# A change to a kernel

A Trainium2 kernel in Tile for eight cores. Each change is traced through the code before it is run; then its result is given, and at the end why.

## The inputs

From the reference program:

~~~python
kernel_name = 'mk_decoder_postln_d1_seqx_r4_eae3f8'
~~~

The reference program's inputs, by name, type and shape, before any split over the cores:

~~~text
x: bfloat16 [64, 128, 256]
ctx_768: bfloat16 [64, 128, 192]
L0_attn_time_decay: bfloat16 [256]
L0_attn_time_first: bfloat16 [256]
L0_attn_Wk: bfloat16 [256, 256]
L0_attn_Wv: bfloat16 [256, 256]
L0_attn_Wr: bfloat16 [256, 256]
L0_attn_Wo: bfloat16 [256, 256]
L0_attn_ln_gamma: bfloat16 [256]
L0_attn_ln_beta: bfloat16 [256]
L0_xattn_Wq: bfloat16 [256, 512]
L0_xattn_Wk: bfloat16 [192, 512]
L0_xattn_Wv: bfloat16 [192, 512]
L0_xattn_Wout: bfloat16 [512, 256]
L0_xattn_bout: bfloat16 [256]
L0_ffn_group_centroids: bfloat16 [8, 256]
L0_ffn_expert_centroids: bfloat16 [32, 256]
L0_ffn_bias: bfloat16 [32]
L0_ffn_wg: bfloat16 [32, 256, 512]
L0_ffn_wu: bfloat16 [32, 256, 512]
L0_ffn_wd: bfloat16 [32, 512, 256]
L0_ffn_sg: bfloat16 [256, 512]
L0_ffn_su: bfloat16 [256, 512]
L0_ffn_sd: bfloat16 [512, 256]
~~~

## The kernel

This version passes the check below. Parts that the changes do not touch are left out, as marked.

~~~python
import numpy as np
import concourse.bass as bass
import concourse.tile as tile
from concourse import mybir
from concourse.masks import make_identity
from concourse.libnrt import ArmIdentity, get_dma_mask_from_physical
F32 = mybir.dt.float32
BF = mybir.dt.bfloat16
I32 = mybir.dt.int32
U32 = mybir.dt.uint32
ALU = mybir.AluOpType
ACT = mybir.ActivationFunctionType
AX = mybir.AxisListType
NT = 8
D = 256
E = 32
CAP = 1280
LCAP = 1024
MAIN = 256
ROW = 132
OOB = 1 << 20
NP, NP3 = 5, 4
RELOAD = (1, 2, 4, 5, 7, 8, 1)
ENG = mybir.EngineType
def input_shard_spec():
    return {}
def kernel(tc, ins, outs):
# ... lines 28 to 30 left out
    xbuf = nc.dram_tensor("xbuf_rows", [E * LCAP, ROW], F32)
    ybuf = nc.dram_tensor("ybuf_rows", [NT * 128 * 4, D], BF)
    with tc.sbuf_pool(name="const", bufs=1) as cp, \
# ... lines 34 to 42 left out
        wgd = ins["L0_ffn_wg"].rearrange("e (kb p) h -> p e kb h", p=128)
        wud = ins["L0_ffn_wu"].rearrange("e (kb p) h -> p e kb h", p=128)
        wdd = ins["L0_ffn_wd"].rearrange("e (kb p) h -> p e kb h", p=128)
        wslots = []
        def weight_slot(pool):
            k = len(wslots)
            wslots.append([pool.tile([128, 2, 2, 512], BF, name="wg%d" % k), pool.tile([128, 2, 2, 512], BF, name="wu%d" % k),
                           pool.tile([128, 2, 4, D], BF, name="wd%d" % k)])
        def load_pair(k, j):
            for t, w in zip(wslots[k], (wgd, wud, wdd)):
                nc.sync.dma_start(out=t[:], in_=w[:, 2 * j:2 * j + 2])
            return wslots[k]
        wpairs = []
        with tc.sbuf_pool(name='pha1', bufs=1, side="right") as ap, tc.sbuf_pool(name='pha2', bufs=3, side="right") as sp:
            a1_cm = tc.sbuf_pool(name='pha3', bufs=1)
            a1 = a1_cm.__enter__()
            x_sb = a1.tile([128, NT, D], BF, name="x_sb")
# ... lines 60 to 62 left out
            vraw = a1.tile([8, 128], BF, name="vraw")
# ... lines 64 to 66 left out
            for n in ("Wk", "Wv", "Wr", "Wo"):
                watt[n] = a1.tile([128, 2, D], BF, name="raw" + n)
                nc.scalar.dma_start(out=watt[n][:], in_=ins["L0_attn_" + n].rearrange("(db p) c -> p db c", p=128))
            ctx_sb = a1.tile([128, NT, 192], BF, name="ctx_sb")
            cv = ins["ctx_768"].rearrange("(i c) t d -> c t i d", c=8)
            nc.sync.dma_start(out=ctx_sb[:], in_=cv[bass.ds(pid_sp, 1)])
            wq = a1.tile([128, 2, 512], BF, name="wq")
            nc.sync.dma_start(out=wq[:], in_=ins["L0_xattn_Wq"].rearrange("(kb p) h -> p kb h", p=128))
            wkx = a1.tile([128, 2, 512], BF, name="wkx")
            wvx = a1.tile([128, 2, 512], BF, name="wvx")
# ... lines 77 to 79 left out
            wout = ap.tile([128, 4, D], BF, name="wout")
            nc.sync.dma_start(out=wout[:], in_=ins["L0_xattn_Wout"].rearrange("(kb p) h -> p kb h", p=128))
            bout = ap.tile([1, D], BF, name="bout")
            nc.sync.dma_start(out=bout[:], in_=ins["L0_xattn_bout"].rearrange("(o d) -> o d", o=1))
            cen = a1.tile([40, D], BF, name="cen")
            nc.sync.dma_start(out=cen[0:8, :], in_=ins["L0_ffn_group_centroids"][:, :])
            nc.sync.dma_start(out=cen[8:40, :], in_=ins["L0_ffn_expert_centroids"][:, :])
            ebias_b = ap.tile([128, E], BF, name="ebias_b")
            nc.sync.dma_start(out=ebias_b[:], in_=ins["L0_ffn_bias"].rearrange("(o d) -> o d", o=1).to_broadcast([128, E]))
            sg = cp.tile([128, 2, 512], BF, name="sg")
            su = cp.tile([128, 2, 512], BF, name="su")
            sd = cp.tile([128, 4, D], BF, name="sd")
# ... lines 92 to 94 left out
            nhalf = cp.tile([128, 8], F32, name="nhalf")
            nc.vector.memset(nhalf[:], -0.5)
            identb = cp.tile([128, 128], BF, name="identb")
            make_identity(nc, identb[:])
            identf = ap.tile([128, 128], F32, name="identf")
            make_identity(nc, identf[:])
            ut = ap.tile([128, 128], BF, name="ut")
            nc.gpsimd.memset(ut[:], 1.0)
            nc.gpsimd.affine_select(out=ut[:], in_=ut[:], compare_op=ALU.is_gt, fill=0.0, base=0,
                                    pattern=[[1, 128]], channel_multiplier=-1)
            ones128 = ap.tile([128, 128], BF, name="ones128")
            nc.vector.memset(ones128[:], 1.0)
            ebase = ap.tile([1, E], BF, name="ebase")
            nc.gpsimd.iota(ebase[:], pattern=[[LCAP, E]], base=0, channel_multiplier=0, allow_small_or_imprecise_dtypes=True)
            eidx = ap.tile([128, E], F32, name="eidx")
            nc.gpsimd.iota(eidx[:], pattern=[[1, E]], base=0, channel_multiplier=0, allow_small_or_imprecise_dtypes=True)
            dest = ap.tile([128, NT, 4], F32, name="dest")
            nc.gpsimd.iota(dest[:], pattern=[[512, NT], [1, 4]], base=0, channel_multiplier=4, allow_small_or_imprecise_dtypes=True)
            rowid = ap.tile([128, 8], F32, name="rowid")
            nc.gpsimd.iota(rowid[:], pattern=[[128, 8]], base=0, channel_multiplier=1, allow_small_or_imprecise_dtypes=True)
            zrow = a1.tile([128, 264], F32, name="zrow")
            nc.vector.memset(zrow[:], 0.0)
            ebias = ap.tile([128, E], F32, name="ebias")
            nc.gpsimd.tensor_copy(ebias[:], ebias_b[:])
            vps = psG.tile([128, 8], BF, name="gg")
            nc.tensor.transpose(vps[:], vraw[:], identb[0:8, 0:8])
            vf = a1.tile([128, 8], F32, name="vf")
            nc.scalar.copy(vf[:], vps[:])
            gamf, betf = vf[:, 4:6], vf[:, 6:8]
            sgv = a1.tile([128, 4], F32, name="sgv")
            nc.scalar.activation(sgv[:], vf[:, 0:4], ACT.Tanh, scale=0.5)
            tdf, tfh = sgv[:, 0:2], sgv[:, 2:4]
            nc.vector.tensor_scalar(tdf, tdf, 0.5, 0.5, ALU.mult, ALU.add)
            nc.vector.tensor_scalar(tfh, tfh, 0.25, 0.25, ALU.mult, ALU.add)
            epsv = cp.tile([128, 2], F32, name="epsv")
            nc.vector.memset(epsv[:, 0:1], 1e-5)
            nc.vector.memset(epsv[:, 1:2], 1e-37)
            selh = ap.tile([128, 4, 128], BF, name="selh")
            nc.vector.memset(selh[:], 0.0)
            for r in range(2):
                nc.gpsimd.affine_select(out=selh[64 * r:64 * r + 4], in_=selh[64 * r:64 * r + 4], compare_op=ALU.not_equal, fill=1.0, base=0,
                                        pattern=[[-1, 4], [0, 128]], channel_multiplier=1)
            nmxs = []
            for q in range(3):
                nmxs.append(ap.tile([128, 2, 64], BF, name="nmx%d" % q))
                nc.vector.memset(nmxs[q][:], 0.0)
            eye8 = a1.tile([32, 8, 8], F32, name="eye8")
            nc.gpsimd.memset(eye8[:], 0.0)
            nc.gpsimd.affine_select(out=eye8[:], in_=eye8[:], compare_op=ALU.not_equal, fill=1.0, base=0,
                                    pattern=[[1, 8], [-1, 8]], channel_multiplier=0)
            mine = ap.tile([32, 8], F32, name="mine")
            pid_v = nc.vector.partition_id()
            nc.vector.tensor_copy(mine[:], eye8[:, bass.ds(pid_v, 1), :].rearrange("p o c -> p (o c)"))
            one32 = ap.tile([32, 128], F32, name="one32")
            nc.vector.memset(one32[:], 1.0)
            zcol = a1.tile([128, 1], F32, name="zcol")
            nc.vector.memset(zcol[:], 0.0)
            Ed = a1.tile([128, 2, 128], F32, name="Ed")
            Fd = a1.tile([128, 2, 128], F32, name="Fd")
            for db in range(2):
                nc.vector.tensor_tensor_scan(Ed[:, db, :], tdf[:, db:db + 1].to_broadcast([128, 128]), zcol[:].to_broadcast([128, 128]), 0.5, ALU.mult, ALU.add)
                nc.vector.tensor_scalar(Fd[:, db, :], Ed[:, db, :], -1.0, tfh[:, db:db + 1], ALU.mult, ALU.add)
            reset = a1.tile([128, 4, 128], F32, name="reset")
            nc.vector.memset(reset[:], 1.0)
            nc.vector.memset(reset[:, :, 0:1], 0.0)
            yz = ybuf[:, :].rearrange("(q p r) d -> q p (r d)", p=128, r=8)
            xz = xbuf[:, :].rearrange("(e q p r) w -> q p e (r w)", e=E, p=128, q=LCAP // MAIN)
            for e in range(0, E, 4):
                nc.sync.dma_start(out=xz[0][:, e:e + 4], in_=zrow[:].unsqueeze(1).to_broadcast([128, 4, 264]))
            for q in range(4):
                nc.sync.dma_start(out=yz[q].rearrange("p (r d) -> p r d", r=4), in_=zrow[:, 0:256].bitcast(BF).unsqueeze(1).to_broadcast([128, 4, 512]))
            for j in range(NP):
                weight_slot(wp)
                wpairs.append(load_pair(j, j))
            wT = {}
            for n in ("Wk", "Wv", "Wr", "Wo"):
                wT[n] = a1.tile([128, 2, D], BF, name=n + "T")
                pt = psG.tile([128, 2, D], BF, name="gg")
# ... lines 173 to 176 left out
            cenf = a1.tile([40, D], F32, name="cenf")
            cjunk = a1.tile([40, D], BF, name="cjunk")
            css = a1.tile([40, 1], F32, name="css")
            nc.vector.tensor_copy(cenf[:], cen[:])
            nc.scalar.activation(cjunk[:], cenf[:], ACT.Square, accum_out=css[:])
            nc.vector.tensor_scalar(css[:], css[:], 1e-24, None, ALU.max)
            nc.gpsimd.tensor_tensor(css[:], css[:], nhalf[0:40, 0:1], ALU.pow)
            nc.vector.tensor_scalar(cenf[:], cenf[:], css[:], None, ALU.mult)
            cT = ap.tile([128, 2, 40], F32, name="cT")
            pc = psG.tile([128, 2, 40], F32, name="gg")
# ... lines 187 to 189 left out
            x1 = cp.tile([128, NT, D], F32, name="x1")
            x2 = cp.tile([128, NT, D], F32, name="x2")
            x2Tb = cp.tile([128, 2, NT * 128], BF, name="x2Tb")
            v_all = ap.tile([128, NT, 8, 65], BF, name="v_all")
            nc.gpsimd.memset(v_all[:, :, :, 64:65], 1.0)
            selacc = ap.tile([128, NT + 1, E], BF, name="selacc")
            nc.vector.memset(selacc[:, 0, :], 0.0)
            cnt_sb = ap.tile([128, NT], F32, name="cnt_sb")
            nc.vector.memset(cnt_sb[:], 0.0)
            scatters = []
            def ln_stats(src, n, tag):
                st = sp.tile([128, n, 6], F32, name=tag + "st")
                mv = sp.tile([128, n, 2], F32, name=tag + "mv")
                for j in range(n):
                    nc.vector.bn_stats(st[:, j, :], src[j])
                    nc.vector.bn_aggr(mv[:, j, :], st[:, j, :])
                rs = sp.tile([128, n], F32, name=tag + "rs")
                nc.vector.tensor_scalar(rs[:], mv[:, :, 1], 1e-5, None, ALU.add)
                nc.gpsimd.tensor_tensor(rs[:], rs[:], nhalf[:, 0:n], ALU.pow)
                return mv, rs
            def stage1(g):
                tl = (2 * g, 2 * g + 1)
                pool, tag = (psT, "tt") if g == 1 else (psG, "gg")
                xn = a1.tile([128, 2, D], BF, name="xn", bufs=2)
# ... lines 214 to 217 left out
                else:
                    nb1 = sp.tile([128, 2], F32, name="l1nb")
# ... lines 220 to 222 left out
                xnT = a1.tile([128, 2, 256], BF, name="xnT", bufs=2)
                pt = pool.tile([128, 2, 256], BF, name=tag)
# ... lines 225 to 229 left out
                for n in ("Wk", "Wv", "Wr"):
                    ps[n] = pool.tile([128, 2, 256], F32, name=tag)
# ... lines 232 to 234 left out
                    if n == "Wk":
                        ksb = a1.tile([128, 512], F32, name="ksb", bufs=2)
                        nc.scalar.copy(ksb[:], ps[n][:].rearrange("p a b -> p (a b)"))
                    if n == "Wv":
                        kv = a1.tile([128, 512], F32, name="kv", bufs=2)
                        nc.vector.tensor_tensor(kv[:], ksb[:], ps[n][:].rearrange("p a b -> p (a b)"), ALU.mult)
                th = a1.tile([128, 512], BF, name="th", bufs=2)
                nc.scalar.activation(th[:], ps["Wr"][:].rearrange("p a b -> p (a b)"), ACT.Tanh, scale=0.5)
                def seg(t):
                    return t[:].rearrange("p (a j b) -> p a j b", a=2, j=2)
                def rows2(t):
                    return t[:].unsqueeze(2).to_broadcast([128, 2, 2, 128])
                nc.vector.tensor_tensor(seg(ksb), seg(kv), rows2(Ed), ALU.mult)
                nc.gpsimd.tensor_tensor(seg(kv), seg(kv), rows2(Fd), ALU.mult)
                S = a1.tile([128, 512], F32, name="S", bufs=2)
# ... lines 250 to 252 left out
                oT = a1.tile([128, 2, 256], BF, name="oT", bufs=2)
                nc.vector.scalar_tensor_tensor(oT[:].rearrange("p a b -> p (a b)"), th[:], 1.0, S[:], ALU.add, ALU.mult)
                pa = pool.tile([128, 2, D], F32, name=tag)
# ... lines 256 to 260 left out
                nb = sp.tile([128, 2], F32, name="l2nb")
                nc.vector.scalar_tensor_tensor(nb[:], mv[:, :, 0], -1.0, rs[:], ALU.mult, ALU.mult)
                x1b = a1.tile([128, 2, D], BF, name="x1b", bufs=2)
# ... lines 264 to 266 left out
            def proj_kv(g):
                tl = (2 * g, 2 * g + 1)
                pool, tag = (psM, "sc") if g < 2 else (psG, "gg")
                cxT = a1.tile([128, 2, 256], BF, name="cxT", bufs=2)
                pt = pool.tile([128, 2, 256], BF, name=tag)
# ... lines 272 to 276 left out
                kT = sp.tile([128, 4, 256], BF, name="kT")
                for h2 in range(2):
                    pk = pool.tile([128, 2, 256], F32, name=tag)
# ... lines 280 to 284 left out
                for j, i in enumerate(tl):
                    js = slice(j * 128, (j + 1) * 128)
                    pv = pool.tile([128, 512], F32, name=tag)
# ... lines 288 to 291 left out
            def proj_q(g, x1b):
                pool, tag = (psT, "tt") if g == 1 else (psG, "gg")
                x1T = a1.tile([128, 2, 256], BF, name="x1T", bufs=2)
                pt = pool.tile([128, 2, 256], BF, name=tag)
# ... lines 296 to 299 left out
                qT = sp.tile([128, 4, 256], BF, name="qT")
                for h2 in range(2):
                    pq = pool.tile([128, 2, 256], F32, name=tag)
# ... lines 303 to 308 left out
            T = {}
            def maxima(i, kT, qT, rs1):
                js = slice((i % 2) * 128, (i % 2 + 1) * 128)
                tt = psT.tile([128, 512], F32, name="tt")
                T[i] = dict(js=js, kT=kT, qT=qT, rs1=rs1[:, i % 2:i % 2 + 1], tt=tt)
                nmx = nmxs[i % 3]
                ss = [psM.tile([128, 4, 128], F32, name="sc") for _ in range(2)]
# ... lines 316 to 323 left out
                nmT = sp.tile([128, 128], BF, name="nmT")
                nc.vector.tensor_copy(nmT[:], pm)
                T[i]["nmT"] = nmT
            def expo(i):
                t = T[i]
                js, kT, qT = t["js"], t["kT"], t["qT"]
                pT = sp.tile([128, 2, 4, 128], BF, name="pT", bufs=2)
                ss = [psM.tile([128, 4, 128], F32, name="sc") for _ in range(2)]
# ... lines 332 to 341 left out
            def values_ln(i):
                t = T[i]
                tt, pT = t["tt"], t["pT"]
                ob = sp.tile([128, 8, 64], BF, name="ob", bufs=2)
                rl = sp.tile([128, 8], F32, name="rl")
                po = psP.tile([128, 7, 65], F32, name="po")
# ... lines 348 to 357 left out
                aT = sp.tile([128, 4, 128], BF, name="aT", bufs=2)
                nc.scalar.copy(aT[:].rearrange("p a b -> p (a b)"), pt)
                pa = psP.tile([128, D], F32, name="po")
# ... lines 361 to 363 left out
                x2p = sp.tile([128, D], F32, name="x2p", bufs=2)
                nc.vector.scalar_tensor_tensor(x2p[:], x1[:, i, :], t["rs1"], pa[:], ALU.mult, ALU.add)
                st = sp.tile([128, 6], F32, name="l3st")
                mv = sp.tile([128, 2], F32, name="l3mv")
                nc.vector.bn_stats(st[:], x2p[:])
                nc.vector.bn_aggr(mv[:], st[:])
                vp = sp.tile([128, 2], F32, name="vp")
                nc.vector.tensor_tensor(vp[:], mv[:, 1:2].to_broadcast([128, 2]), epsv[:], ALU.add)
                rp = sp.tile([128, 2], F32, name="rp")
                nc.gpsimd.tensor_tensor(rp[:], vp[:], nhalf[:, 0:2], ALU.pow)
                nb = sp.tile([128, 1], F32, name="l3nb")
                nc.vector.scalar_tensor_tensor(nb[:], mv[:, 0:1], -1.0, rp[:, 0:1], ALU.mult, ALU.mult)
                nc.scalar.activation(x2[:, i, :], x2p[:], ACT.Identity, scale=rp[:, 0:1], bias=nb[:])
                rows = sp.tile([128, 4, ROW], F32, name="rows")
                rb = rows[:].rearrange("p k w -> p (k w)").bitcast(BF).rearrange("p (k w) -> p k w", k=4)
                nc.scalar.activation(rb[:, :, 0:D], x2p[:].unsqueeze(1).to_broadcast([128, 4, D]), ACT.Identity, scale=rp[:, 0:1], bias=nb[:])
                rinv = sp.tile([128, 1], F32, name="rinv")
# ... lines 381 to 385 left out
                xTf = sp.tile([128, 2, 128], F32, name="xTf", bufs=2)
# ... lines 387 to 392 left out
            def route(i):
# ... lines 394 to 396 left out
                g8 = sp.tile([128, 8], F32, name="g8")
                nc.vector.max(g8[:], gsc[:, 0:8])
                gpen = sp.tile([128, 8], F32, name="gpen")
                nc.vector.tensor_scalar(gpen[:], gsc[:, 0:8], g8[:, 3:4], -1e9, ALU.is_lt, ALU.mult)
                es = sp.tile([128, E], F32, name="es")
# ... lines 402 to 404 left out
                t8 = sp.tile([128, 8], F32, name="t8")
                nc.vector.max(t8[:], es[:])
                i8 = sp.tile([128, 8], U32, name="i8")
                nc.vector.max_index(i8[:], t8[:], es[:])
                nt0 = sp.tile([128, 1], F32, name="nt0")
                nc.vector.tensor_scalar(nt0[:], t8[:, 0:1], -1.0, None, ALU.mult)
                ge = sp.tile([128, 4], F32, name="ge")
                gs = sp.tile([128, 1], F32, name="gs")
                nc.scalar.activation(ge[:], t8[:, 0:4], ACT.Exp, bias=nt0[:], accum_out=gs[:])
                nc.vector.reciprocal(gs[:], gs[:])
                f8 = sp.tile([128, 4], F32, name="f8")
                nc.vector.tensor_copy(f8[:], i8[:, 0:4])
                oh = sp.tile([128, 4, E], F32, name="oh", bufs=2)
                nc.vector.tensor_tensor(oh[:], eidx[:].unsqueeze(1).to_broadcast([128, 4, E]),
                                        f8[:].unsqueeze(2).to_broadcast([128, 4, E]), ALU.is_equal)
                sel = sp.tile([128, E], BF, name="sel")
# ... lines 421 to 431 left out
                slf = sp.tile([128, 4], F32, name="slf")
                nc.vector.tensor_reduce(slf[:], oh[:], AX.X, ALU.add)
                sli = sp.tile([128, 4], I32, name="sli")
# ... lines 435 to 445 left out
            def shared_up(g, hb, hT, slots):
                pg, pu = [sl[:].rearrange("p a b -> p (a b)") if not isinstance(sl, tuple) else sl[0].tile([128, 512], F32, name=sl[1])[:] for sl in slots]
                for p_, w_ in ((pg, sg), (pu, su)):
                    for kb in range(2):
                        nc.tensor.matmul(p_, w_[:, kb, hb * 128:(hb + 1) * 128], x2Tb[:, kb, g * 512:(g + 1) * 512], start=kb == 0, stop=kb == 1)
                sl = shp.tile([128, 512], BF, name="silu", bufs=2)
                nc.scalar.activation(sl[:], pg, ACT.Tanh, scale=0.5)
                return lambda: shared_gate(hb, hT, sl, pg, pu)
            def shared_gate(hb, hT, sl, pg, pu):
                gu = shp.tile([128, 512], F32, name="gu")
                nc.vector.scalar_tensor_tensor(gu[:], sl[:], 1.0, pg, ALU.add, ALU.mult)
                nc.vector.tensor_tensor(hT[:, hb, :], gu[:], pu, ALU.mult)
            def shared_down(g, j, hT, slot):
                i = 4 * g + j
                py = slot[0].tile([128, D], F32, name=slot[1])
                for hb in range(4):
                    nc.tensor.matmul(py[:], hT[:, hb, j * 128:(j + 1) * 128], sd[:, hb, :], start=hb == 0, stop=hb == 3)
                nc.vector.scalar_tensor_tensor(xs[:, i, :], py[:], 0.5, x2[:, i, :], ALU.mult, ALU.add)
            GG, TT, SC, PO = (psG, "gg"), (psT, "tt"), (psM, "sc"), (psP, "po")
            def shared_ffn(g):
                hT = shp.tile([128, 4, 512], BF, name="shT")
                for hb in range(4):
                    shared_up(g, hb, hT, (GG, GG))()
                for j in range(4):
                    shared_down(g, j, hT, GG)
            xs = x1
            G = {}
            def group(g):
                x1b, rs = stage1(g)
                qT = proj_q(g, x1b)
                G[g] = (proj_kv(g), qT, rs)
            group(0)
            group(1)
            for i in range(-1, NT):
# ... lines 480 to 491 left out
                if i == 1:
# ... lines 493 to 497 left out
                    for j in range(NP, NP + NP3):
                        weight_slot(wp3)
                        wpairs.append(load_pair(j, j))
            shared_ffn(0)
            xrv = xbuf[:, :].rearrange("(e r) w -> e r w", e=E)
            def load_rows(b):
                xr = (shp if b in (0, 1, 5, 6) else sp).tile([128, 4, 2, ROW], F32, name="xr", bufs=2 if b in (0, 1, 5, 6) else 3)
                for c in range(2):
                    nc.sync.dma_start(out=xr[:, :, c, :], in_=xrv[4 * b:4 * b + 4, c * 128:c * 128 + 128, :].rearrange("e p w -> p e w"))
                return xr
            xrs = [load_rows(b) for b in range(2)]
            cnt_all = ap.tile([128, 8, NT], F32, name="cnt_all")
            with tc.collective(replica_groups=[list(range(8))], shared_outs=[cnt_all[:]], sems=1) as cc:
                (recv,) = cc.sems
                cc.remote_dma_broadcast_einops(cnt_all[:], cnt_sb[:], remote_sem=recv, repeat="R p f -> S p R f")
                cc.wait_inc(recv, 16, acquire=[cnt_all[:]])
            psG_cm.__exit__(None, None, None)
            psM_cm.__exit__(None, None, None)
            psP_cm.__exit__(None, None, None)
            psT_cm.__exit__(None, None, None)
            psT_cm = tc.psum_pool(name="psX", bufs=2)
            psT = psT_cm.__enter__()
# ... lines 520 to 525 left out
            pus = [psU.tile([128, 2, MAIN], F32, name="pu%d" % h2) for h2 in range(2)]
            ms_cm = tc.manual_schedule(engines={ENG.PE, ENG.DVE, ENG.Activation})
            ms_cm.__enter__()
            hT1 = shp.tile([128, 4, 512], BF, name="shT")
            GG, RT = (psG, "gg"), (psR, "rt")
            gates = [shared_up(1, 0, hT1, (GG, GG)), shared_up(1, 1, hT1, (RT, RT)), shared_up(1, 2, hT1, pus)]
            cn = ap.tile([32, NT, 8], F32, name="cn")
            nc.vector.tensor_copy(cn[:], cnt_all[0:32].rearrange("p c i -> p i c"))
            pre = ap.tile([32, 64], F32, name="pre")
            cnf = cn[:].rearrange("p i c -> p (i c)")
            nc.vector.tensor_tensor_scan(pre[:], one32[:, 0:64], cnf, 0.0, ALU.mult, ALU.add)
            lo = ap.tile([32, 64], F32, name="lo")
            nc.vector.tensor_tensor(lo[:], pre[:], cnf, ALU.subtract)
            nc.vector.tensor_scalar(lo[:], lo[:], float(CAP), None, ALU.min)
            kept = ap.tile([32, 8, NT], F32, name="kept")
            nc.vector.scalar_tensor_tensor(kept[:].rearrange("p c i -> p i c"), pre[:].rearrange("p (i c) -> p i c", c=8), float(CAP),
                                           lo[:].rearrange("p (i c) -> p i c", c=8), ALU.min, ALU.subtract)
            nk = ap.tile([32, 1], F32, name="nk")
            km = ap.tile([32, 8, NT], F32, name="km")
            nc.vector.tensor_tensor(km[:], kept[:], mine[:].unsqueeze(2).to_broadcast([32, 8, NT]), ALU.mult)
            nc.vector.tensor_reduce(nk[:], km[:], AX.XY, ALU.add)
            nkb = ap.tile([32, 128], F32, name="nkb")
            nc.vector.tensor_scalar(nkb[:], one32[:], nk[:], None, ALU.mult)
            gates[0]()
            pn = psT.tile([128, E], F32, name="tr")
            nc.tensor.matmul(pn[:], nkb[:], identf[0:32, 0:32], start=True, stop=True)
            nbc = cp.tile([128, E], F32, name="nbc")
            nc.vector.tensor_copy(nbc[:], pn[:])
            nf = ap.tile([128, 2, E], F32, name="nf")
            nc.vector.tensor_scalar(nf[:, 0, :], nbc[:], 1.0, float(MAIN), ALU.max, ALU.min)
            nc.vector.tensor_scalar(nf[:, 1, :], nbc[:], 128.0, float(D - 1), ALU.is_gt, ALU.mult)
            nc.vector.tensor_scalar(nf[:, 1, :], nf[:, 1, :], 1.0, None, ALU.add)
            nint = cp.tile([128, 2, E], I32, name="nint")
            nc.vector.tensor_copy(nint[:], nf[:])
            mxf = cp.tile([128, 1], F32, name="mxf")
            nc.vector.tensor_reduce(mxf[:], nbc[:], AX.X, ALU.max)
            pen = cp.tile([128, E, 8], F32, name="pen")
            nc.vector.tensor_tensor(pen[:], rowid[:].unsqueeze(1).to_broadcast([128, E, 8]),
                                    nbc[:].unsqueeze(2).to_broadcast([128, E, 8]), ALU.is_ge)
            gates[1]()
            gates.append(shared_up(1, 3, hT1, (GG, GG)))
            nc.scalar.preload_act_table(ACT.Silu)
            gates[2]()
        with tc.sbuf_pool(name='phc', side="right", bufs=2) as sp, tc.sbuf_pool(name='phc1', side="right", bufs=1) as lp:
            yscat = []
            hTs, sls, ysbs = [], [], []
            for q in range(3):
                hTs.append(lp.tile([128, 4, MAIN], BF, name="hT%d" % q))
                nc.gpsimd.memset(hTs[q][:], 0.0)
                sls.append([])
                for h2 in range(2):
                    sls[q].append(lp.tile([128, 2, MAIN], BF, name="sl%d%d" % (q, h2)))
                    nc.gpsimd.memset(sls[q][h2][:], 0.0)
                for _ in range(4):
                    ysbs.append(lp.tile([128, 2, D], BF, name="ysb%d" % len(ysbs)))
                    nc.gpsimd.memset(ysbs[-1][:, 1, :], 0.0)
            def load_counts(et, w, b):
                return nc.values_load_multi_w_load_instructions(
                    nint[0:1, w, 4 * b:4 * b + 4], engines=[et], min_val=1, max_val=MAIN,
                    skip_runtime_bounds_check_because="clamped on the vector engine")[1]
            def set_shapes(eng, base, vals, two):
                regs = [eng.shape_register(base + q) for q in range(4)]
                eng.move_shape(regs, [[(1, v), (MAIN, 2) if two else (1, 1), (1, 1), (1, 1)] for v in vals])
            def sr(eng, e, w):
                return eng.shape_register(e if eng is nc.vector else 16 * w + e % 16)
            def scatter_rows(src, idx):
                s = nc.gpsimd.indirect_dma_start(
                    out=ybuf[:, :], out_offset=bass.IndirectOffsetOnAxis(ap=idx, axis=0),
                    in_=src, in_offset=None, bounds_check=NT * 512 - 1, oob_is_err=False)
                for o in yscat:
                    tc.declare_no_dep(s.ins, o.ins, reason="rows never share a destination")
                yscat.append(s)
            def dests(b, xr):
                di = sp.tile([128, 4, 2], I32, name="di", bufs=8)
                nc.vector.scalar_tensor_tensor(di[:], pen[:, 4 * b:4 * b + 4, 0:2], float(OOB), xr[:, :, :, 128], ALU.mult, ALU.add)
                return di
            def rows_T(e, xr):
                pt = psT.tile([128, 2, MAIN], BF, name="tr")
                xb = xr.rearrange("p c w -> p (c w)").bitcast(BF).rearrange("p (c w) -> p c w", c=2)
                for c in range(2):
                    for kb in range(2):
                        nc.tensor.transpose(pt[:, kb, c * 128:(c + 1) * 128], xb[:, c, kb * 128:(kb + 1) * 128], identb[:])
                xT = sp.tile([128, 2, MAIN], BF, name="xT", bufs=3)
                vr = sr(nc.vector, e, 0)
                nc.vector.tensor_copy(xT[:].shape_from_register(vr), pt[:].shape_from_register(vr))
                return xT
            def gate_up(e, xT, wg, wu):
                hT = hTs[e % 3]
                tr, ar = sr(nc.tensor, e, 0), sr(nc.scalar, e, 0)
                for h2 in range(2):
                    pg = psG.tile([128, 2, MAIN], F32, name="gg")
                    pu = pus[h2]
                    for p_, w_ in ((pg, wg), (pu, wu)):
                        for q in range(2):
                            hb = 2 * h2 + q
                            for kb in range(2):
                                nc.tensor.matmul(p_[:, q, :].shape_from_register(tr), w_[:, kb, hb * 128:(hb + 1) * 128],
                                                 xT[:, kb, :].shape_from_register(tr), start=kb == 0, stop=kb == 1)
                    sl = sls[e % 3][h2]
                    nc.scalar.activation(sl[:].shape_from_register(ar), pg[:].shape_from_register(ar), ACT.Silu)
                    nc.vector.tensor_tensor(hT[:, 2 * h2:2 * h2 + 2, :], sl[:], pu[:], ALU.mult)
            def down(e, xr, di, wd):
                hT, ysb = hTs[e % 3], ysbs[e % 12]
                py = psR.tile([128, 2, D], F32, name="rt")
                tr, ar = sr(nc.tensor, e, 1), sr(nc.scalar, e, 1)
                for c in range(2):
                    for hb in range(4):
                        o_, w_ = py[:, c, :], wd[:, hb, :]
                        if c == 1:
                            o_, w_ = o_.shape_from_register(tr), w_.shape_from_register(tr)
                        nc.tensor.matmul(o_, hT[:, hb, c * 128:(c + 1) * 128], w_, start=hb == 0, stop=hb == 3)
                for c in range(2):
                    o_, i_ = ysb[:, c, :], py[:, c, :]
                    if c == 1:
                        o_, i_ = o_.shape_from_register(ar), i_.shape_from_register(ar)
                    last = nc.scalar.activation(o_, i_, ACT.Copy, scale=xr[:, c, 129:130])
                    scatter_rows(ysb[:, c, :], di[:, c:c + 1])
                return last
            def expert_rows(xr, wg, wu, wd, pen_ap, nck):
                n = nck * 128
                pt = psT.tile([128, 2, n], BF, name="tr")
                xb = xr[:].rearrange("p c w -> p (c w)").bitcast(BF).rearrange("p (c w) -> p c w", c=nck)
                for c in range(nck):
                    for kb in range(2):
                        nc.tensor.transpose(pt[:, kb, c * 128:(c + 1) * 128], xb[:, c, kb * 128:(kb + 1) * 128], identb[:])
                xT = sp.tile([128, 2, n], BF, name="fxT")
                nc.vector.tensor_copy(xT[:], pt[:])
                hT = sp.tile([128, 4, n], BF, name="fhT")
                for h2 in range(2):
                    pg = psG.tile([128, 2, n], F32, name="gg")
                    pu = psG.tile([128, 2, n], F32, name="gg")
                    for p_, w_ in ((pg, wg), (pu, wu)):
                        for q in range(2):
                            hb = 2 * h2 + q
                            for kb in range(2):
                                nc.tensor.matmul(p_[:, q, :], w_[:, kb, hb * 128:(hb + 1) * 128], xT[:, kb, :], start=kb == 0, stop=kb == 1)
                    sl = sp.tile([128, 2, n], BF, name="fsilu")
                    nc.scalar.activation(sl[:], pg[:], ACT.Silu)
                    nc.vector.tensor_tensor(hT[:, 2 * h2:2 * h2 + 2, :], sl[:], pu[:], ALU.mult)
                rfx = xr
                di = sp.tile([128, nck], I32, name="fdi")
                nc.vector.scalar_tensor_tensor(di[:], pen_ap, float(OOB), rfx[:, :, 128], ALU.mult, ALU.add)
                for c in range(nck):
                    py = psR.tile([128, D], F32, name="rt")
                    for hb in range(4):
                        nc.tensor.matmul(py[:], hT[:, hb, c * 128:(c + 1) * 128], wd[:, hb, :], start=hb == 0, stop=hb == 3)
                    ysb = sp.tile([128, D], BF, name="fysb")
                    nc.scalar.activation(ysb[:], py[:], ACT.Copy, scale=rfx[:, c, 129:130])
                    scatter_rows(ysb[:], di[:, c:c + 1])
            xrs += [load_rows(b) for b in range(2, 5)]
            def set_batch(b):
                for eng, et, nw in ((nc.tensor, ENG.PE, 2), (nc.vector, ENG.DVE, 1), (nc.scalar, ENG.Activation, 2)):
                    for w in range(nw):
                        set_shapes(eng, 4 * b if nw == 1 else 16 * w + 4 * (b % 4), load_counts(et, w, b), w == 0 and et != ENG.PE)
            set_batch(0)
            dis = [dests(0, xrs[0])]
            xts = {0: rows_T(0, xrs[0][:, 0]), 1: rows_T(1, xrs[0][:, 1])}
            gates[3]()
            for e in range(E + 1):
                if e < E:
                    if e in (6, 10, 14):
                        xrs.append(load_rows(e // 4 + 4))
                    if e % 4 == 1 and e + 4 < E:
                        set_batch(e // 4 + 1)
                    w = wpairs[e // 2]
                    gate_up(e, xts[e], w[0][:, e % 2], w[1][:, e % 2])
                if e < 4:
                    shared_down(1, e, hT1, RT)
                if e + 2 < E:
                    if (e + 2) % 4 == 0:
                        dis.append(dests((e + 2) // 4, xrs[(e + 2) // 4]))
                    xts[e + 2] = rows_T(e + 2, xrs[(e + 2) // 4][:, (e + 2) % 4])
                if e >= 1:
# ... lines 699 to 701 left out
                    if 0 <= k < len(RELOAD):
                        j = NP + NP3 + k
                        load = nc.sync.dma_start(out=wslots[RELOAD[k]][m][:], in_=(wgd, wud, wdd)[m][:, 2 * j:2 * j + 2])
                        tc.add_manual_dep(load.ins, last.ins.name, mybir.DependencyInfo(mybir.DependencyClass.Sync, mybir.DependencyReason.SCHED_ONLY),
                                          reason="pacing")
                        if m == 0:
                            wpairs.append(wslots[RELOAD[k]])
            ms_cm.__exit__(None, None, None)
            mxi = lp.tile([128, 1], I32, name="mxi")
            nc.vector.scalar_tensor_tensor(mxi[:], ysbs[(E - 1) % 12][:, 0, 0:1], 0.0, mxf[:], ALU.mult, ALU.add)
            mx = nc.values_load(mxi[0:1, 0:1], min_val=0, max_val=LCAP)
            with tc.If(mx > MAIN):
                v8 = sp.tile([128, 8], F32, name="v8", bufs=1)
                nc.vector.max(v8[:], nbc[:])
                e8 = sp.tile([128, 8], U32, name="e8", bufs=1)
                nc.vector.max_index(e8[:], v8[:], nbc[:])
                e8i = sp.tile([128, E], I32, name="e8i", bufs=1)
                nc.vector.memset(e8i[:], 0)
                nc.vector.tensor_copy(e8i[:, 0:8], e8[:])
                over = sp.tile([128, E], F32, name="over", bufs=1)
                nc.vector.tensor_scalar(over[:], nbc[:], float(MAIN), None, ALU.is_gt)
                nov = sp.tile([128, 1], F32, name="nov", bufs=1)
                nc.vector.tensor_reduce(nov[:], over[:], AX.X, ALU.add)
                novi = sp.tile([128, 1], I32, name="novi", bufs=1)
                nc.vector.tensor_copy(novi[:], nov[:])
                src = sp.tile([128, E, 8], F32, name="src", bufs=1)
                nc.gpsimd.iota(src[:], pattern=[[LCAP, E], [128, 8]], base=0, channel_multiplier=1, allow_small_or_imprecise_dtypes=True)
                nc.vector.scalar_tensor_tensor(src[:], pen[:], float(OOB), src[:], ALU.mult, ALU.add)
                def rest_of(ei):
                    wg = sp.tile([128, 2, 512], BF, name="fwg", bufs=1)
                    wu = sp.tile([128, 2, 512], BF, name="fwu", bufs=1)
                    wd = sp.tile([128, 4, D], BF, name="fwd", bufs=1)
                    nc.sync.dma_start(out=wg[:], in_=wgd[:, bass.ds(ei, 1)].rearrange("p o k h -> p (o k) h"))
                    nc.sync.dma_start(out=wu[:], in_=wud[:, bass.ds(ei, 1)].rearrange("p o k h -> p (o k) h"))
                    nc.sync.dma_start(out=wd[:], in_=wdd[:, bass.ds(ei, 1)].rearrange("p o k h -> p (o k) h"))
                    penf = sp.tile([128, 8], F32, name="penf", bufs=1)
                    nc.vector.tensor_copy(penf[:], pen[:, bass.ds(ei, 1), :].rearrange("p o c -> p (o c)"))
                    srcf = sp.tile([128, 8], I32, name="srcf", bufs=1)
                    nc.vector.tensor_copy(srcf[:], src[:, bass.ds(ei, 1), :].rearrange("p o c -> p (o c)"))
                    def chunk(c):
                        xr = sp.tile([128, 1, ROW], F32, name="fxr", bufs=1)
                        nc.vector.memset(xr[:], 0.0)
                        nc.gpsimd.indirect_dma_start(
                            out=xr[:, 0, :], out_offset=None, in_=xbuf[:, :],
                            in_offset=bass.IndirectOffsetOnAxis(ap=srcf[:, c:c + 1], axis=0),
                            bounds_check=E * LCAP - 1, oob_is_err=False)
                        expert_rows(xr, wg, wu, wd, penf[:, c:c + 1], 1)
                    chunk(MAIN // 128)
                    with tc.If(mx > MAIN + 128):
                        for c in range(MAIN // 128 + 1, LCAP // 128):
                            chunk(c)
                nx = nc.values_load(novi[0:1, 0:1], min_val=0, max_val=E)
                with tc.If(nx > 8) as many:
                    with tc.For_i(0, E, 1) as ei:
                        rest_of(ei)
                with many.Else():
                    with tc.For_i(0, nx, 1) as j:
                        rest_of(nc.values_load(e8i[0:1, bass.ds(j, 1)], min_val=0, max_val=E - 1))
            everys = []
            for k in (0, 3, 6):
                for t in wslots[k]:
                    everys.append(t[:].rearrange("p a b c -> p (a b c)").rearrange("p (r i d) -> p r i d", r=8, i=1))
            everys = everys[:NT]
            yv = ybuf[:, :].rearrange("(i p k) d -> i p (k d)", p=128, k=4)
            nc.scalar.preload_act_table(ACT.Sqrt)
            shp_cm.__exit__(None, None, None)
            tp_cm = tc.sbuf_pool(name='tail', bufs=1)
            tp = tp_cm.__enter__()
            NPC = NT
            fins = [tp.tile([128, 1, D], BF, name="fin%d" % q) for q in range(NPC)]
            ov = out.rearrange("(q r) t d -> q t r d", r=8)
            ybs, l4 = [], {}
            for i in range(NT):
                ybs.append(tp.tile([128, 4, D], BF, name="yb", bufs=6))
                nc.sync.dma_start(out=ybs[i][:].rearrange("p k d -> p (k d)"), in_=yv[i])
            def sum_stats(i):
                pf = psG.tile([128, D], F32, name="gg")
                for k in range(4):
                    nc.tensor.matmul(pf[:], identb[:], ybs[i][:, k, :], start=k == 0, stop=k == 3)
                nc.vector.tensor_tensor(xs[:, i, :], pf[:], xs[:, i, :], ALU.add)
                st = tp.tile([128, 6], F32, name="l4st%d" % i)
                mv = tp.tile([128, 2], F32, name="l4mv%d" % i)
                rs = tp.tile([128, 2], F32, name="l4rs%d" % i)
                nc.vector.bn_stats(st[:], xs[:, i, :])
                nc.vector.bn_aggr(mv[:], st[:])
                nc.scalar.activation(rs[:, 0:1], mv[:, 1:2], ACT.Sqrt, bias=epsv[:, 0:1])
                l4[i] = mv, rs
            def normalise(i):
                mv, rs = l4[i]
                nc.vector.reciprocal(rs[:, 0:1], rs[:, 0:1])
                nc.vector.scalar_tensor_tensor(rs[:, 1:2], mv[:, 0:1], -1.0, rs[:, 0:1], ALU.mult, ALU.mult)
                nc.scalar.activation(fins[i][:, 0, :], xs[:, i, :], ACT.Identity, scale=rs[:, 0:1], bias=rs[:, 1:2])
            with tc.collective(replica_groups=[list(range(8))], shared_outs=everys, sems=NPC) as cc:
                with tc.manual_schedule(engines={ENG.DVE, ENG.Activation, ENG.PE}):
                    for i in range(NT):
                        sum_stats(i)
                        if i != 1:
                            normalise(max(i - 1, 0))
                    normalise(NT - 1)
                for arm in tc.SwitchCoreId([ENG.Pool], n=128):
                    core = {ArmIdentity(k, n=128).logical: k for k in range(arm - arm % 8, arm - arm % 8 + 8)}
                    me = arm.logical % 8
# ... lines 804 to 808 left out
                    if me == 0:
                        inc = sum(get_dma_mask_from_physical(k, dst).bit_count() for k in core.values())
                        for q in range(NPC):
                            cc.wait_inc(cc.sems[q], inc, acquire=[everys[q]])
                for r in tc.Switch({ENG.SP: pid_sp}, 8):
                    if r == 0:
                        for q in range(NPC):
                            nc.sync.dma_start(out=ov[q], in_=everys[q][:, :, 0])
            tp_cm.__exit__(None, None, None)
            wp3_cm.__exit__(None, None, None)
            psU_cm.__exit__(None, None, None)
            psG_cm.__exit__(None, None, None)
            psR_cm.__exit__(None, None, None)
            psT_cm.__exit__(None, None, None)
~~~

## The check

Each version is built for the chip and then run in the instruction-level simulator with its race detector on. The run must end, and the outputs must be finite and agree with the reference within bounds. A version can fail by a data race, a semaphore race, a deadlock, NaN or inf, wrong values, a read of memory that it has not written, or a refusal by the build. The simulator fills memory that was never written with NaN and refuses most reads of bytes that still belong to an earlier tile. Tile gives a tile its slot at its first write; tiles of one tag take their slots in the order in which the code first writes them, while other ready work may be reordered; a deadlock over slots is found when the kernel is built. The race detector takes semaphore waits and drains, with what follows from them, as order. Queue order serves between TensorE's matmuls and transposes, except in the row-tile case below; on another engine it does not order a compute instruction's write after an earlier compute instruction's read, whatever the distance. It also counts as data races, when nothing orders them, two engines on one PSUM bank and 32-partition quadrant, reads included; two matmuls from different row tiles of one tiling mode into one bank and quadrant; and two Pool instructions in which different Q7 cores both read or both write the same 16 partitions, the cores being counted from each operand's start partition. A wait on an engine's compute instruction covers its earlier compute instructions. Most reads of SBUF or PSUM bytes last written under another tensor's name are refused, padding included.

## Change 1, to the kernel above

~~~diff
--- before.py
+++ after.py
@@ -166,6 +166,9 @@
             for j in range(NP):
                 weight_slot(wp)
                 wpairs.append(load_pair(j, j))
+            xz2 = xbuf[:, :].rearrange("(e q p) w -> q p e w", p=128, q=LCAP // 128)[MAIN // 128]
+            for e in range(0, E, 8):
+                nc.sync.dma_start(out=xz2[:, e:e + 8], in_=zrow[:, 0:ROW].unsqueeze(1).to_broadcast([128, 8, ROW]))
             wT = {}
             for n in ("Wk", "Wv", "Wr", "Wo"):
                 wT[n] = a1.tile([128, 2, D], BF, name=n + "T")
@@ -677,6 +680,34 @@
                 for eng, et, nw in ((nc.tensor, ENG.PE, 2), (nc.vector, ENG.DVE, 1), (nc.scalar, ENG.Activation, 2)):
                     for w in range(nw):
                         set_shapes(eng, 4 * b if nw == 1 else 16 * w + 4 * (b % 4), load_counts(et, w, b), w == 0 and et != ENG.PE)
+            def top_expert():
+                v8 = lp.tile([128, 8], F32, name="v8")
+                nc.vector.max(v8[:], nbc[:])
+                e8 = lp.tile([128, 8], U32, name="e8")
+                nc.vector.max_index(e8[:], v8[:], nbc[:])
+                e8i = lp.tile([128, E], I32, name="e8i")
+                nc.vector.memset(e8i[:], 0)
+                nc.vector.tensor_copy(e8i[:, 0:8], e8[:])
+                over = lp.tile([128, E], F32, name="over")
+                nc.vector.tensor_scalar(over[:], nbc[:], float(MAIN), None, ALU.is_gt)
+                nov = lp.tile([128, 1], F32, name="nov")
+                nc.vector.tensor_reduce(nov[:], over[:], AX.X, ALU.add)
+                most = lp.tile([128, 1], F32, name="most")
+                nc.vector.tensor_scalar(most[:], mxf[:], float(MAIN + 128), float(E), ALU.is_gt, ALU.mult)
+                nc.vector.tensor_tensor(most[:], most[:], nov[:], ALU.max)
+                mosti = lp.tile([128, 1], I32, name="mosti")
+                nc.vector.tensor_copy(mosti[:], most[:])
+                pen0 = lp.tile([128, 1], F32, name="pen0")
+                nc.vector.tensor_tensor(pen0[:], rowid[:, MAIN // 128:MAIN // 128 + 1], v8[:, 0:1], ALU.is_ge)
+                novi = lp.tile([128, 1], I32, name="novi")
+                nc.vector.tensor_copy(novi[:], nov[:])
+                return e8i, novi, mosti, pen0
+            def rest_weights(ei):
+                w = []
+                for n, sh, d_ in (("fwg", [128, 2, 512], wgd), ("fwu", [128, 2, 512], wud), ("fwd", [128, 4, D], wdd)):
+                    w.append(sp.tile(sh, BF, name=n, bufs=1))
+                    nc.sync.dma_start(out=w[-1][:], in_=d_[:, bass.ds(ei, 1)].rearrange("p o k h -> p (o k) h"))
+                return w
             set_batch(0)
             dis = [dests(0, xrs[0])]
             xts = {0: rows_T(0, xrs[0][:, 0]), 1: rows_T(1, xrs[0][:, 1])}
@@ -691,6 +722,13 @@
                     gate_up(e, xts[e], w[0][:, e % 2], w[1][:, e % 2])
                 if e < 4:
                     shared_down(1, e, hT1, RT)
+                if e == 4:
+                    e8i, novi, mosti, pen0 = top_expert()
+                    top = nc.values_load(e8i[0:1, 0:1], engines=[ENG.SP], min_val=0, max_val=E - 1,
+                                         skip_runtime_bounds_check_because="an index of a maximum")
+                    wtop = rest_weights(top)
+                    xtop = sp.tile([128, 1, ROW], F32, name="fxr", bufs=1)
+                    nc.sync.dma_start(out=xtop[:, 0, :], in_=xrv[bass.ds(top, 1), MAIN:MAIN + 128, :].rearrange("e p w -> p (e w)"))
                 if e + 2 < E:
                     if (e + 2) % 4 == 0:
                         dis.append(dests((e + 2) // 4, xrs[(e + 2) // 4]))
@@ -711,52 +749,42 @@
             nc.vector.scalar_tensor_tensor(mxi[:], ysbs[(E - 1) % 12][:, 0, 0:1], 0.0, mxf[:], ALU.mult, ALU.add)
             mx = nc.values_load(mxi[0:1, 0:1], min_val=0, max_val=LCAP)
             with tc.If(mx > MAIN):
-                v8 = sp.tile([128, 8], F32, name="v8", bufs=1)
-                nc.vector.max(v8[:], nbc[:])
-                e8 = sp.tile([128, 8], U32, name="e8", bufs=1)
-                nc.vector.max_index(e8[:], v8[:], nbc[:])
-                e8i = sp.tile([128, E], I32, name="e8i", bufs=1)
-                nc.vector.memset(e8i[:], 0)
-                nc.vector.tensor_copy(e8i[:, 0:8], e8[:])
-                over = sp.tile([128, E], F32, name="over", bufs=1)
-                nc.vector.tensor_scalar(over[:], nbc[:], float(MAIN), None, ALU.is_gt)
-                nov = sp.tile([128, 1], F32, name="nov", bufs=1)
-                nc.vector.tensor_reduce(nov[:], over[:], AX.X, ALU.add)
-                novi = sp.tile([128, 1], I32, name="novi", bufs=1)
-                nc.vector.tensor_copy(novi[:], nov[:])
-                src = sp.tile([128, E, 8], F32, name="src", bufs=1)
-                nc.gpsimd.iota(src[:], pattern=[[LCAP, E], [128, 8]], base=0, channel_multiplier=1, allow_small_or_imprecise_dtypes=True)
-                nc.vector.scalar_tensor_tensor(src[:], pen[:], float(OOB), src[:], ALU.mult, ALU.add)
-                def rest_of(ei):
-                    wg = sp.tile([128, 2, 512], BF, name="fwg", bufs=1)
-                    wu = sp.tile([128, 2, 512], BF, name="fwu", bufs=1)
-                    wd = sp.tile([128, 4, D], BF, name="fwd", bufs=1)
-                    nc.sync.dma_start(out=wg[:], in_=wgd[:, bass.ds(ei, 1)].rearrange("p o k h -> p (o k) h"))
-                    nc.sync.dma_start(out=wu[:], in_=wud[:, bass.ds(ei, 1)].rearrange("p o k h -> p (o k) h"))
-                    nc.sync.dma_start(out=wd[:], in_=wdd[:, bass.ds(ei, 1)].rearrange("p o k h -> p (o k) h"))
-                    penf = sp.tile([128, 8], F32, name="penf", bufs=1)
-                    nc.vector.tensor_copy(penf[:], pen[:, bass.ds(ei, 1), :].rearrange("p o c -> p (o c)"))
-                    srcf = sp.tile([128, 8], I32, name="srcf", bufs=1)
-                    nc.vector.tensor_copy(srcf[:], src[:, bass.ds(ei, 1), :].rearrange("p o c -> p (o c)"))
-                    def chunk(c):
-                        xr = sp.tile([128, 1, ROW], F32, name="fxr", bufs=1)
-                        nc.vector.memset(xr[:], 0.0)
-                        nc.gpsimd.indirect_dma_start(
-                            out=xr[:, 0, :], out_offset=None, in_=xbuf[:, :],
-                            in_offset=bass.IndirectOffsetOnAxis(ap=srcf[:, c:c + 1], axis=0),
-                            bounds_check=E * LCAP - 1, oob_is_err=False)
-                        expert_rows(xr, wg, wu, wd, penf[:, c:c + 1], 1)
-                    chunk(MAIN // 128)
-                    with tc.If(mx > MAIN + 128):
-                        for c in range(MAIN // 128 + 1, LCAP // 128):
-                            chunk(c)
-                nx = nc.values_load(novi[0:1, 0:1], min_val=0, max_val=E)
-                with tc.If(nx > 8) as many:
-                    with tc.For_i(0, E, 1) as ei:
-                        rest_of(ei)
-                with many.Else():
-                    with tc.For_i(0, nx, 1) as j:
-                        rest_of(nc.values_load(e8i[0:1, bass.ds(j, 1)], min_val=0, max_val=E - 1))
+                expert_rows(xtop, *wtop, pen0[:], 1)
+                mo = nc.values_load(mosti[0:1, 0:1], min_val=0, max_val=E)
+                with tc.If(mo > 1):
+                    isx = sp.tile([128, E], F32, name="isx", bufs=1)
+                    e8f = sp.tile([128, 1], F32, name="e8f", bufs=1)
+                    nc.vector.tensor_copy(e8f[:], e8i[:, 0:1])
+                    nc.vector.tensor_scalar(isx[:], eidx[:], e8f[:], None, ALU.is_equal)
+                    nc.vector.tensor_tensor(pen[:, :, MAIN // 128], pen[:, :, MAIN // 128], isx[:], ALU.max)
+                    src = sp.tile([128, E, 8], F32, name="src", bufs=1)
+                    nc.gpsimd.iota(src[:], pattern=[[LCAP, E], [128, 8]], base=0, channel_multiplier=1, allow_small_or_imprecise_dtypes=True)
+                    nc.vector.scalar_tensor_tensor(src[:], pen[:], float(OOB), src[:], ALU.mult, ALU.add)
+                    def rest_of(ei):
+                        wg, wu, wd = rest_weights(ei)
+                        penf = sp.tile([128, 8], F32, name="penf", bufs=1)
+                        nc.vector.tensor_copy(penf[:], pen[:, bass.ds(ei, 1), :].rearrange("p o c -> p (o c)"))
+                        srcf = sp.tile([128, 8], I32, name="srcf", bufs=1)
+                        nc.vector.tensor_copy(srcf[:], src[:, bass.ds(ei, 1), :].rearrange("p o c -> p (o c)"))
+                        def chunk(c):
+                            xr = sp.tile([128, 1, ROW], F32, name="fxr", bufs=1)
+                            nc.vector.memset(xr[:], 0.0)
+                            nc.gpsimd.indirect_dma_start(
+                                out=xr[:, 0, :], out_offset=None, in_=xbuf[:, :],
+                                in_offset=bass.IndirectOffsetOnAxis(ap=srcf[:, c:c + 1], axis=0),
+                                bounds_check=E * LCAP - 1, oob_is_err=False)
+                            expert_rows(xr, wg, wu, wd, penf[:, c:c + 1], 1)
+                        chunk(MAIN // 128)
+                        with tc.If(mx > MAIN + 128):
+                            for c in range(MAIN // 128 + 1, LCAP // 128):
+                                chunk(c)
+                    nx = nc.values_load(novi[0:1, 0:1], min_val=0, max_val=E)
+                    with tc.If(nx > 8) as many:
+                        with tc.For_i(0, E, 1) as ei:
+                            rest_of(ei)
+                    with many.Else():
+                        with tc.For_i(0, nx, 1) as j:
+                            rest_of(nc.values_load(e8i[0:1, bass.ds(j, 1)], min_val=0, max_val=E - 1))
             everys = []
             for k in (0, 3, 6):
                 for t in wslots[k]:
~~~

### Trace

1. Hunks in order.
 - Hunk 1: four extra SP DMAs write zeros into `xbuf` rows 256 to 383 of each expert, read from `zrow[:, 0:ROW]`.
 - Hunk 2: defines `top_expert` (new `lp` tiles v8, e8, e8i, over, nov, most, mosti, pen0, novi; reads `nbc`, `mxf`, `rowid`) and `rest_weights` (`sp` tags fwg, fwu, fwd, bufs=1).
 - Hunk 3: at `e == 4`, calls both, loads `top` on SP, and loads `xtop` (tag fxr) from `xrv`.
 - Hunk 4: rewrites the overflow branch. The first chunk uses `xtop` and `wtop`. A nested `If(mo > 1)` rebuilds `pen`, reading `eidx`, and then runs the old loops.

2. Hunk 1 shapes. `"(e q p) w -> q p e w"` with p=128 and q=1024//128=8, indexed by 256//128=2, gives rows e*1024+256+p as [128, 32, 132]. At e=0 the slice is experts 0 to 7, a middle one is 16 to 23, and the last is 24 to 31. The source `zrow[:, 0:132].unsqueeze(1).to_broadcast([128, 8, 132])` matches. `zrow` is memset before this and `a1` is still open. The old `xz[0]` covers rows 0 to 255 (q=4, r=2), so the two sets are disjoint. The row scatters are in left-out lines of `route`. They target `xbuf` later in the trace, and the printed lines show no exemption against the zero fills. No fault shows here.

3. Could the direct load of `xtop` meet unwritten DRAM? `xrv[bass.ds(top, 1), 256:384, :]` is rearranged to [128, 132]. All 128 rows of every expert are either zero-filled or scattered over. With a count of 300, rows 256 to 299 are real and 300 to 383 are zeros. The zero fill closes this.

4. The register `top`. `e8i[:, 0:8]` is copied from `max_index` output after the memset to 0, so element 0 lies in 0..31. It is loaded on SP only, and its users are `nc.sync.dma_start` calls only. The engine matches.

5. The DVE operands of `top_expert`. `max` over [128, 32] gives 8 values and `max_index` writes U32. `most = (mxf > 384) * 32`, then max with `nov`. With one expert at 300, most=1 and the nested branch is skipped, since the single chunk did the work. With one expert at 400, most=32 and the nested branch runs. With two experts at 300, most=2 and it runs as well. The integer range 0..32 fits `max_val=E`. The selection logic holds.

6. Would the top expert's chunk 2 be scattered twice? In the nested branch, `isx` marks the top expert and `pen[:, :, 2]` is raised to 1 there. `src` then becomes at least OOB for those rows, so the gather skips them and `xr` stays at its zero memset. `di` becomes at least 1<<20, so the scatter skips too. Chunks 3 to 7 are unaffected. The logic is correct.

7. Tags with bufs=1. `wtop` and `xtop` hold fwg, fwu, fwd and fxr from e=4 until `expert_rows(xtop, *wtop, pen0[:], 1)`. The next tiles of those tags are written only inside `If(mo > 1)`, after that call. The expert loop does not use these tags. There is no cycle over these slots.

8. Lifetimes of the tiles read by moved lines. `nbc`, `mxf` and `pen` come from `cp`, the outer const pool, so they live. What of `rowid` in
`nc.vector.tensor_tensor(pen0[:], rowid[:, MAIN // 128:MAIN // 128 + 1], v8[:, 0:1], ALU.is_ge)`?
Its allocation reads `rowid = ap.tile([128, 8], F32, name="rowid")`, and `ap` is `pha1`, opened with `side="right"`. That `with` block ends after `gates[2]()`, where the `phc` and `phc1` block begins, also `side="right"`. In the passing kernel the last read of `rowid` is the `pen` computation inside the block. The new read comes at e=4, inside the phc block, after `pha1` is closed. The same holds for `eidx = ap.tile([128, E], F32, name="eidx")`, now read by the `isx` line.

9. Do the phc pools need the bytes of `pha1`? Both blocks start from the same right-side edge. Ahead of `rowid` in `ap`, the printed tiles total about 4 KiB per partition: wout 2048, bout 512, ebias_b 64, identf 512, ut and ones128 256 each, ebase 64, eidx 128, dest 128. Left-out tiles may add to this. The phc `sp` pool holds three `xr` buffers of 4*2*132*4 = 4224 bytes, three `xT` of 1024 bytes and more, so it spans `rowid`'s place. Those tiles are first written early: `xrs += [load_rows(b) for b in range(2, 5)]`, then `rows_T(0, ...)` and `rows_T(1, ...)`, all traced before e=4.

10. How does that meet the slot rule? A tile's release depends on all its accessors. With the new read, the release of `rowid` waits for `tensor_tensor(pen0...)`. DVE is under `manual_schedule(engines={PE, DVE, Activation})`, so this read keeps its written place behind the `xT` copies of `rows_T(0)` and `rows_T(1)` and the `dests(0, ...)` write of `di`. It also follows gate_up 0 to 4. Those writes need phc space, which needs `pha1` released, which needs the late read. This forms a cycle: DVE's `di`/`xT` write → space of `pha1` → release of `rowid` → DVE's `pen0` op → the earlier DVE ops.

11. Could the cycle fail to form? If the closing of `pha1` counted only accessors before it, the phc loads would overwrite `rowid` and the read would meet another tile's bytes. If the builder rejects a tile of a closed pool outright, the build refuses. The Trainium skill does not say which. In each case the read at e=4 is illegitimate on every schedule, since it does not depend on counts. The `eidx` read is also met at build, but it comes later.

12. PSUM in the overflow call. `expert_rows` uses psT "tr", psG "gg" and psR "rt" as before, with the same order of users, and no bank is added.

13. Weighing. The indexing, zero fill and count logic hold. The decisive fault is reading `rowid` (and later `eidx`) after their right-side pool is closed and its space is wanted by phc tiles written earlier in DVE's fixed order. With releases tied to all accessors, the forecast is a slot deadlock reported at build. The next likeliest failure is a read of bytes now owned by another tile.

Verdict before the run: it deadlocks (chance of passing: 6 in 100).

### Result

The version deadlocked.

~~~text
concourse.bass_interp.DeadlockException: Deadlock detected!
Tile xr_2716 (needed by I-2717, InstDMACopy from kernel.py::509) is waiting for a slot of tag 'xr' (without tag= or offset=, a tile's tag is its name) of pool 'shp' (bufs=2); all of that tag's slots are held by xr_2014, xr_2017.
If the tiles on a line above must be live at the same time, raise bufs= for their tag or give some of them another tag.
Core 0, ins I-2117, BassTilePoolBoundary (release boundary of pool pha1) from kernel.py::56 deadlocked waiting for instruction I-2562, InstTensorTensor from kernel.py::701 to complete in instruction I-2117
Core 0, ins I-2117, BassTilePoolBoundary (release boundary of pool pha1) from kernel.py::56 deadlocked waiting for instruction I-4375, InstTensorScalarPtr from kernel.py::758 to complete in instruction I-2117
Core 0, ins I-2118, BassTilePoolBoundary (alloc boundary of pool phc) from kernel.py::572 deadlocked waiting for instruction I-2117, BassTilePoolBoundary (release boundary of pool pha1) from kernel.py::56 to complete in instruction I-2118
Core 0, ins I-2167, InstDMACopy from kernel.py::509 deadlocked waiting for instruction I-2118, BassTilePoolBoundary (alloc boundary of pool phc) from kernel.py::572 to complete in instruction I-2167
Core 0, ins I-2168, InstDMACopy from kernel.py::509 deadlocked waiting for instruction I-2118, BassTilePoolBoundary (alloc boundary of pool phc) from kernel.py::572 to complete in instruction I-2168
Core 0, ins I-2170, InstDMACopy from kernel.py::509 deadlocked waiting for instruction I-2167, InstDMACopy from kernel.py::509 to start in instruction I-2170
Core 0, ins I-2171, InstDMACopy from kernels/tile_own_89ed5ee6b81
~~~

## Trying a fix

Steps 8 to 10 found it: I-2117, the release boundary of `pha1`, waits for I-2562, likely the `pen0` read of `rowid`, and for I-4375, likely the `isx` read of `eidx`. `phc` waits behind it. Both tiles must outlive `pha1`; the message is cut.

~~~diff
--- before.py
+++ after.py
@@ -107,9 +107,9 @@
             ebase = ap.tile([1, E], BF, name="ebase")
             nc.gpsimd.iota(ebase[:], pattern=[[LCAP, E]], base=0, channel_multiplier=0, allow_small_or_imprecise_dtypes=True)
-            eidx = ap.tile([128, E], F32, name="eidx")
+            eidx = cp.tile([128, E], F32, name="eidx")
             nc.gpsimd.iota(eidx[:], pattern=[[1, E]], base=0, channel_multiplier=0, allow_small_or_imprecise_dtypes=True)
             dest = ap.tile([128, NT, 4], F32, name="dest")
             nc.gpsimd.iota(dest[:], pattern=[[512, NT], [1, 4]], base=0, channel_multiplier=4, allow_small_or_imprecise_dtypes=True)
-            rowid = ap.tile([128, 8], F32, name="rowid")
+            rowid = cp.tile([128, 8], F32, name="rowid")
             nc.gpsimd.iota(rowid[:], pattern=[[128, 8]], base=0, channel_multiplier=1, allow_small_or_imprecise_dtypes=True)
             zrow = a1.tile([128, 264], F32, name="zrow")
~~~

With `rowid` and `eidx` in `cp`, no printed late read keeps `pha1` from its release, and `phc` can be allocated. `cp` grows by 32 + 128 = 160 bytes per partition, which now also count beside `phc`. The main remaining risk is hidden behind the first fault: `wtop` and `xtop` hold single slots, are last read inside the `If`, and the nested branch takes the same slots again. A pass is more likely than not. Chance of passing: 76 in 100.

The patched version deadlocked.

~~~text
concourse.bass_interp.DeadlockException: Deadlock detected!
Tile fwg_4407 (needed by I-4371, BassTileConditionalBlock from kernel.py::754) is waiting for a slot of tag 'fwg' (without tag= or offset=, a tile's tag is its name) of pool 'phc' (bufs=1); all of that tag's slots are held by fwg_2568.
If the tiles on a line above must be live at the same time, raise bufs= for their tag or give some of them another tag.
Core 0 deadlocked waiting for tile slot fwg_4407 (space=SB, bytes=262144, tag=Some("fwg_phc_2119")) in instruction I-4371
~~~

### A second try, on top of the first

The first fault is gone; one that it hid now shows. I-4371, a BassTileConditionalBlock from kernel.py::754, likely `tc.If(mx > MAIN)`, needs fwg_4407 of pool `phc`, and fwg_2568 holds the only slot. `rest_weights` takes that tile at `e == 4` for `wtop`; `expert_rows(xtop, *wtop, pen0[:], 1)` reads it inside the conditional, and `rest_of` asks for a new `fwg` deeper in the same block. The block is scheduled as one unit, so the old tile's release comes only after a block that needs its slot to start. Step 7's order of calls inside the block cannot help. `fwu`, `fwd` and `fxr` repeat the slip. A repair can let the rest use the tiles already held. Rewriting them needs no second 2048-byte slot per weight, unlike raising bufs.

~~~diff
--- before.py
+++ after.py
@@ -703,10 +703,11 @@
                 nc.vector.tensor_copy(novi[:], nov[:])
                 return e8i, novi, mosti, pen0
+            wtop = []
             def rest_weights(ei):
-                w = []
-                for n, sh, d_ in (("fwg", [128, 2, 512], wgd), ("fwu", [128, 2, 512], wud), ("fwd", [128, 4, D], wdd)):
-                    w.append(sp.tile(sh, BF, name=n, bufs=1))
-                    nc.sync.dma_start(out=w[-1][:], in_=d_[:, bass.ds(ei, 1)].rearrange("p o k h -> p (o k) h"))
-                return w
+                for k, (n, sh, d_) in enumerate((("fwg", [128, 2, 512], wgd), ("fwu", [128, 2, 512], wud), ("fwd", [128, 4, D], wdd))):
+                    if k == len(wtop):
+                        wtop.append(sp.tile(sh, BF, name=n, bufs=1))
+                    nc.sync.dma_start(out=wtop[k][:], in_=d_[:, bass.ds(ei, 1)].rearrange("p o k h -> p (o k) h"))
+                return wtop
             set_batch(0)
             dis = [dests(0, xrs[0])]
@@ -768,5 +769,5 @@
                         nc.vector.tensor_copy(srcf[:], src[:, bass.ds(ei, 1), :].rearrange("p o c -> p (o c)"))
                         def chunk(c):
-                            xr = sp.tile([128, 1, ROW], F32, name="fxr", bufs=1)
+                            xr = xtop
                             nc.vector.memset(xr[:], 0.0)
                             nc.gpsimd.indirect_dma_start(
~~~

The nested branch now rewrites the three tiles of `wtop` and `xtop`, so the conditional block asks for no new slot of `fwg`, `fwu`, `fwd` or `fxr`. Each rewrite waits for the earlier reads as an ordinary dependency, and no space is added. The risk lies in tiles from outside being rewritten within `For_i` and nested `If` blocks, and in whatever the build did not reach, such as the register `top` or the direct read of `xbuf`. A pass remains likely. Chance of passing: 77 in 100.

The patched version passed the check.

The patched version passed the check; it was not run on a chip. Both patches cure their faults and keep the whole change. No run tested the `fwu`, `fwd` and `fxr` reuse apart from `fwg`, and nothing printed shows whether the inputs of the check enter the nested branch. Try 2's "likely `tc.If(mx > MAIN)`" is false: by the diff's numbering, line 754 is `with tc.If(mo > 1):`, nested in it. What is given up is small: `xtop` and `wtop` cannot serve two experts at once, as with the single slots.

## Why change 1 failed

Two rules decide this. The first message shows that a pool's release waits for every reader of its tiles, however late in the code, and that, by default, a later pool on its bytes waits for that release. The cycle closes at the late readers: the `isx` line reads `eidx` of `pha1` and writes a tile of `phc`, so `phc` waits for an instruction that itself needs `phc`. In the kernel before the change, the printed reads of `rowid` and `eidx` all stand before `pha1` closes.

The second message shows the other rule: a conditional block is one unit and does not start while a tile that it does not use holds the only slot of a tag that its tiles need. `wtop` and `xtop` are allocated outside `tc.If(mx > MAIN)` and last read within it, so their release likely comes only after that outer block. The nested `tc.If(mo > 1)` inside it asks for the same single slots, so it waits for something that can follow only its own enclosing block. Before the change, these tags were allocated and last read inside the overflow branch, so no tile from outside held their slots. Rewriting the held tiles turns the wait for a slot into an ordinary wait for earlier reads.

On a chip. The build stops while the instructions are being ordered, so no program exists and nothing reaches a chip.

The trace in hindsight. The forecast was right about the deadlock. Step 8 decided it by finding `rowid` and `eidx` read after `pha1` closed, and step 10 drew the cycle; the printed part of the message shows its pool boundaries and late readers, not the arm through DVE's order. Step 11 left open whether the builder would refuse the tile or let it be overwritten; the message settles that the release waits for every late reader. Step 9 assumed the overlap of the two right-side pools, and the boundary of `phc` waiting on that of `pha1` bears the dependence out. Step 7 is false: it took the written order of the calls as enough and found no cycle over the one-buffer tags, but the run after the first patch deadlocked on `fwg`. Step 13 therefore weighed one fault where there were two. Step 2 rested on left-out scatter lines, and the patched version keeps those fills and passes.

To carry over. When a change moves or adds a read of a tile to a later phase, check which pool owns the tile and whether that pool closes before a same-side pool opens. If the reading instruction itself writes a tile of the new pool, or must follow work that needs that pool, as earlier work in a manually scheduled engine's order may, the late read closes a cycle. When a tile is written outside a conditional and last read inside it, allow no new tile within that conditional that needs the slot it holds: rewrite the held tile, give the new tile another tag, or raise `bufs`.
